# A change to a kernel

A Trainium2 kernel in raw Bass. Each change is traced through the code before it is run; then its result is given, and at the end why.

## The inputs

From the reference program:

~~~python
kernel_name = 'mk_decoder_postln_d1_seqx_r2_14f615'
~~~

The reference program's inputs, by name, type and shape:

~~~text
x: float32 [16, 512, 512]
ctx_1024: float32 [16, 512, 512]
L0_attn_Wqkv: float32 [1536, 512]
L0_attn_bqkv: float32 [1536]
L0_attn_Wproj: float32 [512, 512]
L0_attn_bproj: float32 [512]
L0_attn_scale: float32 []
L0_xattn_wqg: float32 [512]
L0_xattn_bqg: float32 [512]
L0_xattn_wkg: float32 [512]
L0_xattn_bkg: float32 [512]
L0_xattn_wvg: float32 [512]
L0_xattn_bvg: float32 [512]
L0_xattn_wql: float32 [512]
L0_xattn_bql: float32 [512]
L0_xattn_wkl: float32 [512]
L0_xattn_bkl: float32 [512]
L0_xattn_wvl: float32 [512]
L0_xattn_bvl: float32 [512]
L0_xattn_wp: float32 [512]
L0_xattn_bp: float32 [512]
L0_ffn_Wr: float32 [512, 8]
L0_ffn_br: float32 [8]
L0_ffn_W1: float32 [8, 512, 2048]
L0_ffn_b1: float32 [8, 2048]
L0_ffn_W2: float32 [8, 2048, 512]
L0_ffn_b2: float32 [8, 512]
~~~

## The kernel

This version passes the check below. Parts that the changes do not touch are left out, as marked.

~~~python
import concourse.bass as bass
from concourse import mybir
from contextlib import ExitStack
F32 = mybir.dt.float32
F32R = mybir.dt.float32r
U32 = mybir.dt.uint32
ALU = mybir.AluOpType
ACT = mybir.ActivationFunctionType
AX = mybir.AxisListType
P = 128
NB = 16
T = 512
C = 512
CC = C // P
TT = T // P
HD = 32
NH = C // HD
XH = 4
DFF = 2048
# ... lines 20 to 25 stand in the diff
def need(eng, sem, batch, per, upto):
    if isinstance(batch, int):
        if batch * per + upto <= 0:
            return
        eng.wait_ge(sem, min(batch * per + upto, NB * per))
    else:
        eng.wait_ge(sem, batch * per + upto)
def need_alone(eng, sem, batch, per, upto, const_sem, const):
    if not isinstance(batch, int):
        eng.wait_ge(const_sem, const)
    need(eng, sem, batch, per, upto)
def staged(eng, body):
    for i in range(3):
        body(i)
# ... lines 40 to 43 left out
def inside(b):
    return not isinstance(b, int) or 0 <= b < NB
def mixers(nc, d, idx, x2_dram, x2_stored):
    with ExitStack() as ctx:
        def sb(name, shape, dt=F32):
            return ctx.enter_context(nc.sbuf_tensor(name, shape, dt))
        def sem(name):
            return ctx.enter_context(nc.semaphore(name))
        w = {"hi": sb("w_hi", [P, 4, CC, C], F32R), "lo": sb("w_lo", [P, 4, CC, C], F32R)}
        WK, WV, WQ, WPROJ = range(4)
        rows = sb("rows", [P, 9, C])
        WKG, BKG, WKL, BKL, WVG, BVG, WVL, BVL, BPROJ = range(9)
        cols = sb("cols", [P, 6, XH])
        WQG, BQG, WQL, BQL, WP, BP = range(6)
        b_qkv = sb("b_qkv", [P, 3 * CC])
        sb_qkv = sb("sb_qkv", [P, 3 * CC])
        scale = sb("scale", [P, 1])
        wr = sb("wr", [P, CC, NE])
        br = sb("br", [1, NE])
# ... lines 63 to 69 stand in the diff
        wp2 = sb("wp2", [P, XH])
        xT_raw = sb("xT_raw", [P, CC, T])
        xT_hi = sb("xT_hi", [P, CC, T], F32R)
        xT_lo = sb("xT_lo", [P, CC, T], F32R)
        e_k, r_k = sb("e_k", [P, T]), sb("r_k", [P, T])
        e_q, r_q = sb("e_q", [P, T]), sb("r_q", [P, T])
        k_sum, kv_sum, q = sb("k_sum", [P, T]), sb("kv_sum", [P, T]), sb("q", [P, T])
# ... lines 77 to 84 stand in the diff
        x2 = sb("x2", [P, TT, C])
        c_col = sb("c_col", [P, XH])
        diag = sb("diag", [P, XH, P])
        s_x = sb("s_x", [P, XH])
        s_q = sb("s_q", [P, 2, XH])
        s_a = sb("s_a", [P, 2, XH, P])
        neg_max = sb("neg_max", [P, 2, XH])
        neg_scaled = sb("neg_scaled", [P, 2, XH])
        e_sum = sb("e_sum", [P, 2, XH])
        e_rec = sb("e_rec", [P, 2, XH])
        e_rec2 = sb("e_rec2", [P, 2, XH])
        a_v = sb("a_v", [P, 2, XH, P])
        junk_v = sb("junk_v", [P, 2, P])
        k_const = sb("k_const", [P, 2, XH])
        k_all, k_all2 = sb("k_all", [P, XH]), sb("k_all2", [P, XH])
        aT = sb("aT", [P, XH, P])
        const_b = sb("const_b", [P, C])
        x_sum = sb("x_sum", [P, 2, C])
        m_col = sb("m_col", [P, CC])
        logits = sb("logits", [1, NE])
        top = sb("top", [1, NE])
        found = sb("found", [1, NE], U32)
        stats = sb("stats", [P, 2, TT, 6])
        mv = sb("mv", [P, 2, TT, 2])
        var_e, rstd, m_r, shift = (sb(n, [P, 2, TT]) for n in ("var_e", "rstd", "m_r", "shift"))
        bank = [ctx.enter_context(nc.psum_tensor(f"bank{i}", [P, 512], F32)) for i in range(8)]
        K_BANK, V_BANK, Q_BANK, DEN_BANK, G_BANK, C_BANK = bank[0], bank[1], bank[2], bank[3], bank[6], bank[7]
# ... lines 112 to 124 stand in the diff
        xhi_done, xlo_done = sem("xhi_done"), sem("xlo_done")
        k_mm, v_mm, q_mm = sem("k_mm"), sem("v_mm"), sem("q_mm")
        ek_done, eq_done = sem("ek_done"), sem("eq_done")
        k_done, kv_done, kc_done = sem("k_done"), sem("kv_done"), sem("kc_done")
        kvc_done, q_done, qk_done, num_done = sem("kvc_done"), sem("q_done"), sem("qk_done"), sem("num_done")
        den_mm, den_max, rden_done, rb_mm = sem("den_mm"), sem("den_max"), sem("rden_done"), sem("rb_mm")
        y_done, yhi_done, ylo_done = sem("y_done"), sem("yhi_done"), sem("ylo_done")
        proj_mm, xb_done, res1_done = sem("proj_mm"), sem("xb_done"), sem("res1_done")
        st_done = [sem("st1_done"), sem("st2_done")]
        mv_done = [sem("mv1_done"), sem("mv2_done")]
        ve_done = [sem("ve1_done"), sem("ve2_done")]
        rstd_done = [sem("rstd1_done"), sem("rstd2_done")]
        mr_done = [sem("mr1_done"), sem("mr2_done")]
        shift_done = [sem("shift1_done"), sem("shift2_done")]
        x1_done, x2_done = sem("x1_done"), sem("x2_done")
        g_mm, sx_mm, c_mm = sem("g_mm"), sem("sx_mm"), sem("c_mm")
        csum_done, diag_done, sx_done, sq_done = sem("csum_done"), sem("diag_done"), sem("sx_done"), sem("sq_done")
        sc_done = sem("sc_done")
        max_done, nmax_done = sem("max_done"), sem("nmax_done")
        exp_done = sem("exp_done")
        rec_done, rec2_done = sem("rec_done"), sem("rec2_done")
        av_done = sem("av_done")
        asum_done, kall_done, kall2_done, diag2_done = (sem(n) for n in ("asum_done", "kall_done", "kall2_done", "diag2_done"))
        aT_mm, kb_mm, aT_done, kb_done, x1c_done = (sem(n) for n in ("aT_mm", "kb_mm", "aT_done", "kb_done", "x1c_done"))
        out_mm, res2_done = sem("out_mm"), sem("res2_done")
        mean_mm, mcol_done, route_mm, logit_done, top_done, idx_done = (
            sem(n) for n in ("mean_mm", "mcol_done", "route_mm", "logit_done", "top_done", "idx_done"))
        found_done = sem("found_done")
# ... lines 153 to 159 stand in the diff
            sp.dma_start(w_raw[WK], d["w_attn"][WK]).then_inc(w_in[WK], 16)
            sp.dma_start(w_raw[WV], d["w_attn"][WV]).then_inc(w_in[WV], 16)
            sp.dma_start(cols[:, :, :], d["cols"]).then_inc(small_in, 16)
            sp.dma_start(b_qkv[:, :], d["b_qkv"]).then_inc(small_in, 16)
            sp.dma_start(scale[:, :], d["scale"].broadcast_to([P, 1])).then_inc(small_in, 16)
            sp.dma_start(w_raw[WQ], d["w_attn"][WQ]).then_inc(w_in[WQ], 16)
            sp.dma_start(w_raw[WPROJ], d["w_attn"][WPROJ]).then_inc(w_in[WPROJ], 16)
            sp.dma_start(rows[:, :, :], d["rows"].broadcast_to([P, 9, C])).then_inc(consts_in, 16)
            sp.dma_start(wr[:, :, :], d["wr"]).then_inc(consts_in, 16)
            sp.dma_start(br[:, :], d["br"]).then_inc(consts_in, 16)
            def step(i):
                a, b, c, e = i, i - 1, i - 2, i - 3
                if inside(i + 1):
                    need(sp, xhi_done, a, 1, 1)
# ... lines 174 to 176 left out
                    need(sp, out_mm, c, TT, TT)
                    need(sp, csum_done, c, XH, XH)
                    sp.dma_start(ctx_T[:, :, :], dyn(d["ctxT"], b)).then_inc(ctxT_in, 16)
                if inside(c):
                    need(sp, x2_done, c, TT, TT)
                    sp.dma_start(dyn(x2_dram, c), x2[:, :, :]).then_inc(x2_stored, 16)
                if inside(a):
                    need(sp, x1_done, b, TT, TT)
                    sp.dma_start(x_tok[:, :, :], dyn(d["x_tok"], a)).then_inc(xtok_in, 16)
                if inside(a):
                    need(sp, g_mm, b, 1, 1)
                    sp.dma_start(ctx_tok[:, :, :], dyn(d["ctx_tok"], a)).then_inc(ctx_in, 16)
            staged(sp, step)
# ... lines 190 to 208 stand in the diff
            pool.wait_ge(consts_in, 16 * 3)
            def rstd_of(n, b):
                need(pool, mv_done[n], b, TT, TT)
                need(pool, x1_done if n == 0 else x2_done, b - 1, TT, TT)
                pool.tensor_tensor(var_e[:, n, :], mv[:, n, :, 1], ln_eps[:, :], ALU.add).then_inc(ve_done[n], 1)
                need(pool, ve_done[n], b, 1, 1)
                pool.tensor_tensor(rstd[:, n, :], var_e[:, n, :], half[:, :], ALU.pow).then_inc(rstd_done[n], 1)
                need(pool, rstd_done[n], b, 1, 1)
                pool.tensor_tensor(m_r[:, n, :], mv[:, n, :, 0], rstd[:, n, :], ALU.mult).then_inc(mr_done[n], 1)
                need(pool, mr_done[n], b, 1, 1)
                pool.tensor_tensor(shift[:, n, :], m_r[:, n, :], minus[:, :], ALU.mult).then_inc(shift_done[n], 1)
            def tile_sum(n, b, x, x_done, used, done):
                need(pool, x_done, b, TT, TT)
                need(pool, used, b - 1, 1, 1)
                pool.tensor_tensor(x_sum[:, n, :], x[:, 0, :], x[:, 1, :], ALU.add).then_inc(done, 1)
                for t in range(2, TT):
                    need(pool, done, b, TT - 1, t - 1)
                    pool.tensor_tensor(x_sum[:, n, :], x_sum[:, n, :], x[:, t, :], ALU.add).then_inc(done, 1)
            def step(i):
                b, c = i - 1, i - 2
                if inside(b):
                    need(pool, xtok_in, b, 16, 16)
                    pool.tensor_tensor(x_tok[:, :, :], x_tok[:, :, :],
                                       rows[:, BPROJ:BPROJ + 1, :].broadcast_to([P, TT, C]), ALU.add).then_inc(xb_done, 1)
# ... lines 233 to 236 left out
                if inside(c):
                    need(pool, kall2_done, c, 1, 1)
                    need(pool, c_mm, c, 1, 1)
                    pool.tensor_tensor(diag[:, :, :], ident[:, :].unsqueeze(1).broadcast_to([P, XH, P]),
                                       k_all2[:, :].unsqueeze(2).broadcast_to([P, XH, P]), ALU.mult).then_inc(diag2_done, 1)
# ... lines 242 to 244 left out
                    for t in range(TT):
                        pool.tensor_tensor(x1[:, t, :], x1[:, t, :], const_b[:, :], ALU.add).then_inc(x1c_done, 1)
                if inside(b):
                    need(pool, csum_done, b, XH, XH)
                    need(pool, kb_mm, c, 1, 1)
                    pool.tensor_tensor(diag[:, :, :], ident[:, :].unsqueeze(1).broadcast_to([P, XH, P]),
                                       c_col[:, :].unsqueeze(2).broadcast_to([P, XH, P]), ALU.mult).then_inc(diag_done, 1)
# ... lines 252 to 254 left out
                if inside(b):
                    tile_sum(0, b, x1, x1_done, sx_mm, xsum_done)
# ... lines 257 to 260 left out
        def _(act):
            def split_weights(n):
                act.wait_ge(w_in[n], 16)
                act.activation(w["hi"][:, n, :, :].rearrange("p t n -> p (t n)"), w_raw[n], ACT.Copy).then_inc(w_hi_done, 1)
# ... lines 265 to 276 left out
            def split_x(b):
                need(act, xT_in, b, 16, 16)
                need(act, q_mm, b - 1, CC, CC)
                act.activation(xT_hi[:, :, :], xT_raw[:, :, :], ACT.Copy).then_inc(xhi_done, 1)
            def normalise(n, b):
                need(act, shift_done[n], b, 1, 1)
                if n == 0:
                    need(act, res2_done, b - 1, TT, TT)
                src, dst, done = ((x_tok, x1, x1_done), (x2, x2, x2_done))[n]
                for t in range(TT):
                    act.activation(dst[:, t, :], src[:, t, :], ACT.Identity, bias=shift[:, n, t:t + 1],
                                   scale=rstd[:, n, t:t + 1]).then_inc(done, 1)
            split_x(0)
            for n in range(3):
                split_weights(n)
            act.wait_ge(preset, 4)
            def exps(c, v):
                need(act, nmax_done, c, 2, v + 1)
                need(act, av_done, c - 1, 4 * XH, 4 * XH)
                for h in range(XH):
                    act.activation(s_a[:, v, h, :], s_a[:, v, h, :], ACT.Exp, bias=neg_scaled[:, v, h:h + 1],
                                   scale=XSCALE, accum_out=e_sum[:, v, h:h + 1]).then_inc(exp_done, 1)
# ... lines 299 to 315 stand in the diff
                    need(act, proj_mm, c, TT, TT)
                    for cc in range(CC):
                        need(act, y_done, b, CC, cc + 1)
                        act.activation(y_hi[:, cc, :], y[:, cc, :], ACT.Copy).then_inc(yhi_done, 1)
                if inside(a):
                    features(a, 0, (1,))
                if isinstance(a, int) and a == 0:
                    split_weights(WPROJ)
                if inside(a):
                    features(a, 1, (0,))
                if inside(c):
                    exps(c, 0)
                if inside(c):
# ... lines 329 to 332 left out
                if inside(c):
                    need(act, aT_mm, c, 1, 1)
                    need(act, out_mm, c - 1, TT, TT)
                    act.activation(aT[:, :, :], g_ps, ACT.Copy).then_inc(aT_done, 1)
                    need(act, kb_mm, c, 1, 1)
                    need(act, csum_done, b - 1, XH, XH)
                    act.activation(const_b[:, :], C_BANK[:, :], ACT.Copy).then_inc(kb_done, 1)
                if inside(a):
                    features(a, 2, (1,))
                if inside(b):
# ... lines 343 to 345 left out
                    for h in range(XH):
                        need(act, csum_done, b, XH, h)
                        act.activation(const_b[:, :], ctx_T[:, h, :], ACT.Copy,
# ... lines 349 to 361 left out
        def _(dve):
            def presets():
                dve.wait_ge(small_in, 16 * 3)
                dve.tensor_scalar(sb_qkv[:, :], b_qkv[:, :], scale[:, 0:1], None, ALU.mult).then_inc(preset, 1)
                dve.tensor_scalar(nbq[:, 0, :], cols[:, BQG, :], float(T), None, ALU.mult).then_inc(preset, 1)
                dve.tensor_scalar(nbq[:, 1, :], cols[:, BQL, :], float(T), None, ALU.mult).then_inc(preset, 1)
                dve.tensor_scalar(wp2[:, :], cols[:, WP, :], 2.0, None, ALU.mult).then_inc(preset, 1)
# ... lines 369 to 374 left out
            def keys(a, cc):
                need(dve, ek_done, a, 2 * CC, 2 * cc + 2)
                need(dve, qk_done, a, CC, cc)
                dve.scalar_tensor_tensor(k_sum[:, :], e_k[:, :], 1.0, r_k[:, :], ALU.min, ALU.add).then_inc(k_done, 1)
            def values(a, cc):
                need(dve, v_mm, a, CC, cc + 1)
                need(dve, k_done, a, CC, cc + 1)
                need(dve, num_done, a, CC, cc)
                dve.scalar_tensor_tensor(kv_sum[:, :], V_BANK[:, :], b_qkv[:, 2 * CC + cc:2 * CC + cc + 1],
                                         k_sum[:, :], ALU.add, ALU.mult).then_inc(kv_done, 1)
                need(dve, kv_done, a, CC, cc + 1)
                dve.tensor_tensor_scan(k_sum[:, :], k_sum[:, :], k_sum[:, :], 0.0, ALU.add, ALU.bypass).then_inc(kc_done, 1)
                dve.tensor_tensor_scan(kv_sum[:, :], kv_sum[:, :], kv_sum[:, :], 0.0, ALU.add, ALU.bypass).then_inc(kvc_done, 1)
            def queries(a, cc):
                need(dve, eq_done, a, 2 * CC, 2 * cc + 2)
                dve.scalar_tensor_tensor(q[:, :], e_q[:, :], 1.0, r_q[:, :], ALU.min, ALU.add).then_inc(q_done, 1)
# ... lines 391 to 393 left out
                dve.tensor_tensor(qk[:, cc, :], q[:, :], k_sum[:, :], ALU.mult).then_inc(qk_done, 1)
            def numerator(a, cc):
# ... lines 396 to 398 left out
                dve.tensor_tensor(y[:, cc, :], q[:, :], kv_sum[:, :], ALU.mult).then_inc(num_done, 1)
            def residual(n, b, t):
                mm, res, done, src, dst = ((proj_mm, x_tok, res1_done, x_tok, x_tok),
                                           (out_mm, x1, res2_done, x1, x2))[n]
# ... lines 403 to 409 left out
                ps = WIDE[t % 2]
                dve.tensor_tensor(dst[:, t, :], ps[:, :], src[:, t, :], ALU.add).then_inc(done, 1)
            def statistics(n, b, tiles):
                done = (res1_done, res2_done)[n]
                x = (x_tok, x2)[n]
                for t in tiles:
                    need(dve, done, b, TT, t + 1)
                    need(dve, mv_done[n], b - 1, TT, TT)
                    dve.bn_stats(stats[:, n, t, :], x[:, t, :]).then_inc(st_done[n], 1)
            def moments(n, b):
                for t in range(TT):
                    need_alone(dve, st_done[n], b, TT, t + 1, preset, 4)
                    if t == 0:
# ... lines 423 to 430 stand in the diff
                need(dve, sq_done, c, 3, 2)
                dve.tensor_tensor(s_q[:, :, :], s_q[:, :, :], nbq[:, :, :], ALU.add).then_inc(sq_done, 1)
            def row(n):
                return rows[:, n, :].rearrange("p (h e) -> p h e", h=XH)
            def per_channel(col):
                return col.unsqueeze(2).broadcast_to([P, XH, P])
            def scores_inner(c):
                need(dve, g_mm, c, 1, 1)
                need(dve, c_mm, c, 1, 1)
                need(dve, av_done, c - 1, 4 * XH, 4 * XH)
                for v, (wq, bq) in enumerate(((WQG, BQG), (WQL, BQL))):
                    dve.tensor_tensor(s_a[:, v, :, :], g_ps, per_channel(cols[:, wq, :]), ALU.mult).then_inc(sc_done, 1)
                    dve.tensor_tensor(a_v[:, v, :, :], c_ps, per_channel(cols[:, bq, :]), ALU.mult).then_inc(sc_done, 1)
            def scores_outer(c):
                need(dve, sc_done, c, 12, 4)
                for v in range(2):
                    dve.tensor_tensor(s_a[:, v, :, :], s_a[:, v, :, :], a_v[:, v, :, :], ALU.add).then_inc(sc_done, 1)
                for v, wk in enumerate((WKG, WKL)):
                    need(dve, sc_done, c, 12, 5 + v)
                    dve.tensor_tensor(s_a[:, v, :, :], s_a[:, v, :, :], row(wk), ALU.mult).then_inc(sc_done, 1)
            def scores_bias(c):
                need(dve, sq_done, c, 3, 3)
                need(dve, sc_done, c, 12, 6)
                for v, bk in enumerate((BKG, BKL)):
                    dve.tensor_tensor(a_v[:, v, :, :], row(bk), per_channel(s_q[:, v, :]), ALU.mult).then_inc(sc_done, 1)
            def scores_max(c):
                for v in range(2):
                    need(dve, sc_done, c, 12, 9 + v)
                    dve.tensor_tensor(s_a[:, v, :, :], s_a[:, v, :, :], a_v[:, v, :, :], ALU.add).then_inc(sc_done, 1)
                for v in range(2):
                    need(dve, sc_done, c, 12, 11 + v)
                    dve.reduce_max(neg_max[:, v, :], s_a[:, v, :, :], AX.X).then_inc(max_done, 1)
                for v in range(2):
                    need(dve, max_done, c, 2, v + 1)
                    dve.tensor_scalar(neg_scaled[:, v, :], neg_max[:, v, :], -XSCALE, None, ALU.mult).then_inc(nmax_done, 1)
            def weigh(c, v):
                pairs = ((WVG, BVG), (WVL, BVL))
                need(dve, exp_done, c, 2 * XH, (v + 1) * XH)
                dve.reciprocal(e_rec[:, v, :], e_sum[:, v, :]).then_inc(rec_done, 1)
                need(dve, rec_done, c, 2, v + 1)
                dve.tensor_tensor(e_rec2[:, v, :], e_rec[:, v, :], wp2[:, :], ALU.mult).then_inc(rec2_done, 1)
# ... lines 472 to 474 left out
                for h in range(XH):
                    need(dve, av_done, c, 4 * XH, 2 * XH * v + max(h - 1, 0))
                    dve.scalar_tensor_tensor(junk_v[:, h % 2, :], s_a[:, v, h, :], e_rec2[:, v, h:h + 1],
                                             rows[:, bv, h * P:h * P + P],
                                             ALU.mult, ALU.mult, accum_out=k_const[:, v, h:h + 1]).then_inc(av_done, 1)
                for h in range(XH):
                    dve.scalar_tensor_tensor(a_v[:, v, h, :], s_a[:, v, h, :], e_rec2[:, v, h:h + 1],
                                             rows[:, wv, h * P:h * P + P], ALU.mult, ALU.mult).then_inc(av_done, 1)
                    if v == 1 and h == 0:
                        need(dve, av_done, c, 4 * XH, 3 * XH)
                        dve.tensor_tensor(k_all[:, :], k_const[:, 0, :], k_const[:, 1, :], ALU.add).then_inc(kall_done, 1)
                    if v == 1 and h == 1:
                        need(dve, kall_done, c, 1, 1)
                        need(dve, diag2_done, c - 1, 1, 1)
                        dve.tensor_tensor(k_all2[:, :], k_all[:, :], cols[:, BP, :], ALU.add).then_inc(kall2_done, 1)
                if v == 1:
                    need(dve, av_done, c, 4 * XH, 4 * XH)
                    dve.tensor_tensor(a_v[:, 0, :, :], a_v[:, 0, :, :], a_v[:, 1, :, :], ALU.add).then_inc(asum_done, 1)
            def choose(c):
                need(dve, route_mm, c, 1, 1)
                dve.tensor_tensor(logits[:, :], route_ps, br[:, :], ALU.add).then_inc(logit_done, 1)
# ... lines 496 to 500 left out
                dve.tensor_copy(idx[0:1, c:c + 1] if isinstance(c, int) else idx[0:1, bass.ds(c, 1)],
                                found[:, 0:1]).then_inc(idx_done, 1)
            def split_x(b):
                need(dve, xhi_done, b, 1, 1)
                need(dve, q_mm, b - 1, CC, CC)
                dve.tensor_tensor(xT_lo[:, :, :], xT_raw[:, :, :], xT_hi[:, :, :].bitcast(F32), ALU.subtract).then_inc(xlo_done, 1)
            split_x(0)
            split_weights(WK)
            split_weights(WV)
            presets()
            split_weights(WQ)
            dve.wait_ge(w_lo_done, 3)
            def times_reciprocal(b, cc):
                need(dve, rb_mm, b, CC, cc + 1)
                need(dve, num_done, b, CC, cc + 1)
                dve.tensor_tensor(y[:, cc, :], y[:, cc, :], WIDE[cc % 2][:, :], ALU.mult).then_inc(y_done, 1)
            def step(i):
# ... lines 518 to 545 stand in the diff
                    queries(a, 0)
                    numerator(a, 0)
                if isinstance(a, int) and a == 0:
                    split_weights(WPROJ)
                if inside(a):
                    keys(a, 1)
                    values(a, 1)
                if inside(e):
                    choose(e)
                if inside(c):
                    weigh(c, 0)
                if inside(a):
                    queries(a, 1)
                    numerator(a, 1)
                if inside(c):
                    weigh(c, 1)
                if inside(a):
                    keys(a, 2)
                    values(a, 2)
# ... lines 565 to 588 left out
                if inside(a):
                    keys(a, 3)
                    values(a, 3)
# ... lines 592 to 598 left out
        def _(pe):
            def product(out, pairs, done):
                n = 0
                for (ah, al), (bh, bl) in pairs:
                    for lhsT, rhs in ((ah, bh), (ah, bl), (al, bh)):
                        last = pe.matmul(out, lhsT, rhs, start=(n == 0), stop=(n == 3 * len(pairs) - 1))
                        n += 1
                last.then_inc(done, 1)
            PARTS = {"k": (WK, K_BANK, k_mm, ek_done, 2), "v": (WV, V_BANK, v_mm, kv_done, 1), "q": (WQ, Q_BANK, q_mm, eq_done, 2)}
            def qkv(a, cc, which):
                part, ps, done, free, per = PARTS[which]
                if isinstance(a, int) and a == 0 and cc == 0:
                    pe.wait_ge(w_lo_done, part + 1)
                if cc == 0:
                    need(pe, xhi_done, a, 1, 1)
                    need(pe, xlo_done, a, 1, 1)
                need(pe, free, a, per * CC, per * cc)
                es = slice(cc * P, cc * P + P)
                product(ps[:, :], [((w["hi"][:, part, j, es], w["lo"][:, part, j, es]), (xT_hi[:, j, :], xT_lo[:, j, :]))
                                   for j in range(CC)], done)
            def project(b, t):
                ts = slice(t * P, t * P + P)
                product(WIDE[t % 2][:, :], [((y_hi[:, j, ts], y_lo[:, j, ts]), (w["hi"][:, WPROJ, j, :], w["lo"][:, WPROJ, j, :]))
                                            for j in range(CC)], proj_mm)
            def step(i):
                a, b, c, e = i, i - 1, i - 2, i - 3
                if inside(a):
                    qkv(a, 0, "k")
                if inside(b):
                    need(pe, qk_done, b, CC, CC)
                    if isinstance(b, int) and b == 0:
# ... lines 630 to 636 stand in the diff
                            last = pe.matmul(DEN_BANK[s * SEG:s * SEG + SEG, 0:P], head_sum[:, cc, :], qk[:, cc, s * P:s * P + P],
                                             start=(cc == 0), stop=(cc == CC - 1))
# ... lines 639 to 676 stand in the diff
                    qkv(a, 2, "v")
                if inside(b):
                    need(pe, yhi_done, b, CC, CC)
                    need(pe, ylo_done, b, CC, CC)
                    need(pe, y_done, b, CC, CC)
                    project(b, 0)
                    project(b, 1)
                if inside(c):
                    need(pe, asum_done, c, 1, 1)
                    for h in range(XH):
                        last = pe.transpose(G_BANK[:, h * P:h * P + P], a_v[:, 0, h, :], ident[:, :])
                    last.then_inc(aT_mm, 1)
                    need(pe, diag2_done, c, 1, 1)
                    pe.matmul(c_ps, ones[:, :], diag[:, :, :], start=True, stop=True).then_inc(kb_mm, 1)
                if inside(a):
                    qkv(a, 2, "q")
                if inside(c):
                    need(pe, aT_done, c, 1, 1)
                    need(pe, ctxT_in, c, 16, 16)
                    for t in range(TT):
                        if t < 2:
                            need(pe, res1_done, b, TT, t + 1)
                        else:
                            need(pe, res2_done, c, TT, t - 1)
                        for h in range(XH):
                            last = pe.matmul(WIDE[t % 2][:, h * P:h * P + P], ctx_T[:, h, t * P:t * P + P], aT[:, h, :],
                                             start=True, stop=True)
                        last.then_inc(out_mm, 1)
                if inside(b):
                    for t in (2, 3):
                        need(pe, res1_done, b, TT, t - 1)
                        need(pe, res2_done, c, TT, t + 1)
                        project(b, t)
                if inside(a):
                    for which in "kvq":
                        qkv(a, 3, which)
                if inside(b):
                    need(pe, diag_done, b, 1, 1)
                    need(pe, kb_done, c, 1, 1)
                    pe.matmul(c_ps, ones[:, :], diag[:, :, :], start=True, stop=True).then_inc(c_mm, 1)
                if inside(b):
# ... lines 718 to 720 left out
                    for h in range(XH):
                        hs = slice(h * P, h * P + P)
                        for t in range(TT):
                            last = pe.matmul(g_ps[:, h, :], x1[:, t, hs], ctx_tok[:, t, hs], start=(t == 0), stop=(t == TT - 1))
                    last.then_inc(g_mm, 1)
            staged(pe, step)
def dyn(ap, b):
    return ap[b] if isinstance(b, int) else ap[bass.ds(b, 1)].rearrange("a p t n -> p (a t) n")
def experts(nc, d, idx, x2_dram, out):
    with ExitStack() as ctx:
        def sb(name, shape, dt=F32):
            return ctx.enter_context(nc.sbuf_tensor(name, shape, dt))
        def sem(name):
            return ctx.enter_context(nc.semaphore(name))
# ... lines 735 to 738 left out
        raw = sb("raw", [P, NR, 2 * C])
        w_hi, w_lo = sb("we_hi", [P, NW, 2 * C], F32R), sb("we_lo", [P, NW, 2 * C], F32R)
        x_res = [sb(f"x_res{i}", [P, TT, C]) for i in range(2)]
        xT_hi = [sb(f"x2T_hi{i}", [P, CC, T], F32R) for i in range(2)]
        xT_lo = [sb(f"x2T_lo{i}", [P, CC, T], F32R) for i in range(2)]
        hid = sb("hid", [P, 2, T])
        h_hi, h_lo = sb("h_hi", [P, NR, T], F32R), sb("h_lo", [P, NR, T], F32R)
        b1 = sb("b1", [P, 2, FC])
        b2 = sb("b2", [P, 2, C])
        ident = sb("ident_e", [P, P])
        half, ln_eps, minus = (sb(n, [P, TT]) for n in ("half_e", "ln_eps_e", "minus_e"))
        stats, mv = sb("stats_e", [P, TT, 6]), sb("mv_e", [P, TT, 2])
        var_e, rstd, m_r, shift = (sb(n, [P, TT]) for n in ("var_f", "rstd_f", "m_r_f", "shift_f"))
        acc = [ctx.enter_context(nc.psum_tensor(f"acc{t}", [P, C], F32)) for t in range(TT)]
        h_ps = [ctx.enter_context(nc.psum_tensor(f"h_ps{i}", [P, T], F32)) for i in range(2)]
        t_ps = [ctx.enter_context(nc.psum_tensor(f"t_ps{i}", [P, T], F32)) for i in range(2)]
        made = sem("made_e")
# ... lines 756 to 779 left out
        def w_wait(eng, b, f):
            if isinstance(b, int) and f >= FC:
                b, f = b + 1, f - FC
            eng.wait_ge(w_in[f % NR], b * (16 * FC // NR) + 16 * (f // NR + 1))
        def after_last(b, f):
            return isinstance(b, int) and b * FC + f >= NB * FC
        @block.sync
        def _(sp):
            sp.dma_start(x_res[0][:, :, :], x2_dram[0]).then_inc(x_in[0], 16)
            def step(b, parity):
# ... lines 790 to 793 left out
                sp.dma_start(b2[:, parity, :], d["b2"][bass.ds(e, 1), :].broadcast_to([P, C])).then_inc(b_in[parity], 16)
# ... lines 795 to 811 left out
        def _(pool):
            pool.memset(ident[:, :], 0.0).then_inc(made, 1)
            pool.memset(half[:, :], -0.5).then_inc(made, 1)
            pool.memset(ln_eps[:, :], EPS_LN).then_inc(made, 1)
            pool.memset(minus[:, :], -1.0).then_inc(made, 1)
            pool.wait_ge(made, 4)
            pool.affine_select(out=ident[:, :], in_=ident[:, :], compare_op=ALU.not_equal, fill=1.0, base=0,
                               pattern=[[-1, P]], channel_multiplier=1).then_inc(made, 1)
            def step(b, parity):
                need(pool, tr_mm, b, CC, CC)
                b_wait(pool, b, parity)
                pool.tensor_tensor(x_res[parity][:, :, :], x_res[parity][:, :, :],
                                   b2[:, parity:parity + 1, :].broadcast_to([P, TT, C]), ALU.add).then_inc(xb_done, 1)
                need(pool, mv_done, b, TT, TT)
                need(pool, norm_done, b - 1, TT, TT)
                pool.tensor_tensor(var_e[:, :], mv[:, :, 1], ln_eps[:, :], ALU.add).then_inc(ve_done, 1)
                need(pool, ve_done, b, 1, 1)
                pool.tensor_tensor(rstd[:, :], var_e[:, :], half[:, :], ALU.pow).then_inc(rstd_done, 1)
                need(pool, rstd_done, b, 1, 1)
                pool.tensor_tensor(m_r[:, :], mv[:, :, 0], rstd[:, :], ALU.mult).then_inc(mr_done, 1)
                need(pool, mr_done, b, 1, 1)
                pool.tensor_tensor(shift[:, :], m_r[:, :], minus[:, :], ALU.mult).then_inc(shift_done, 1)
            paired(pool, step)
        @block.scalar
        def _(act):
            def split_w(b, f):
# ... lines 838 to 841 left out
                act.activation(w_hi[:, f % NW, :], raw[:, f % NR, :], ACT.Copy).then_inc(whi_done, 1)
            def split_x(b, parity, j):
                need(act, tr_mm, b, CC, j + 1)
                need(act, up_mm, b - 2, FC, FC)
                act.activation(xT_hi[parity][:, j, :], t_ps[j % 2][:, :], ACT.Copy).then_inc(xhi_done, 1)
# ... lines 847 to 872 left out
        def _(dve):
# ... lines 874 to 888 left out
            def step(b, parity):
# ... lines 890 to 901 left out
                for t in range(TT):
# ... lines 903 to 908 left out
                    dve.tensor_tensor(x, acc[t][:, :], x, ALU.add).then_inc(res_done, 1)
            def statistics(b, parity, tiles):
# ... lines 911 to 918 left out
                for t in range(TT):
                    need_alone(dve, st_done, b, TT, t + 1, made, 5)
# ... lines 921 to 926 left out
        def _(pe):
            pe.wait_ge(made, 5)
            def transpose_x(b, parity, j):
                pe.wait_ge(x_in[parity], (b - parity) * 8 + 16)
                need(pe, xlo_done, b, CC, j - 1)
                for t in range(TT):
                    last = pe.transpose(t_ps[j % 2][:, t * P:t * P + P], x_res[parity][:, t, j * P:j * P + P], ident[:, :])
                last.then_inc(tr_mm, 1)
            for j in range(CC):
                transpose_x(0, 0, j)
            def up(b, parity, f):
# ... lines 938 to 943 left out
                for j in range(CC):
                    js = slice(j * P, j * P + P)
                    for wx, xx in ((w_hi, xT_hi), (w_hi, xT_lo), (w_lo, xT_hi)):
                        last = pe.matmul(h_ps[f % 2][:, :], wx[:, s, js], xx[parity][:, j, :], start=(n == 0), stop=(n == 3 * CC - 1))
                        n += 1
                last.then_inc(up_mm, 1)
            def down(b, f):
# ... lines 951 to 953 left out
                for t in range(TT):
                    ts = slice(t * P, t * P + P)
                    if f == 0:
                        need(pe, res_done, b - 1, TT, t + 1)
                    for n, (hx, wx) in enumerate(((h_hi, w_hi), (h_hi, w_lo), (h_lo, w_hi))):
                        last = pe.matmul(acc[t][:, :], hx[:, s, ts], wx[:, sw, C:], start=(f == 0 and n == 0),
                                         stop=(f == FC - 1 and n == 2))
                    if f == FC - 1 and t < TT - 1:
                        last.then_inc(acc_mm, 1)
                last.then_inc(down_mm, 1)
# ... lines 964 to 973 left out
def build(nc, d, out):
    x2_dram = nc.dram_tensor("x2_scratch", [NB, P, TT, C], F32, kind="Internal").ap()
# ... lines 976 to 980 left out
def kernel(**inputs):
# ... lines 982 to 985 left out
    def tokens(x):
        return x.reshape(NB, TT, P, C).transpose(0, 2, 1, 3)
    def channels(x):
        return x.transpose(0, 2, 1).reshape(NB, CC, P, T).transpose(0, 2, 1, 3)
    def column(v):
        return v.reshape(-1, P).T
    def weights(w):
        return w.T.reshape(CC, P, -1).transpose(1, 0, 2)
# ... lines 994 to 996 left out
    w1 = g["L0_ffn_W1"].reshape(NE, CC, P, FC, P).transpose(0, 3, 2, 1, 4).reshape(NE, FC, P, C)
    w2 = g["L0_ffn_W2"].reshape(NE, FC, P, C)
# ... lines 999 to 1021 left out
    out = nc.dram_tensor("out_dram", (NB, P, TT, C), F32, kind="ExternalOutput").ap()
# ... lines 1023 to 1025 left out
    return got.transpose(0, 2, 1, 3).reshape(NB, T, C)
~~~

## The check

Each version is built for the chip and then run in the instruction-level simulator with its race detector on. The run must end, and the outputs must be finite and agree with the reference within bounds. A version can fail by a data race, a semaphore race, a deadlock, NaN or inf, wrong values, a read of memory that it has not written, or a refusal by the build. The simulator fills memory that was never written with NaN and refuses most reads of bytes that still belong to an earlier tile.

## Change 1, to the kernel above

~~~diff
--- before.py
+++ after.py
@@ -20,6 +20,7 @@
 FC = DFF // P
 NE = 8
 SEG = P // TT
+SUM = 32
 EPS_DEN = 0.001
 EPS_LN = 1e-05
 XSCALE = float(C) ** -0.5
@@ -63,7 +64,8 @@
         ident = sb("ident", [P, P])
         ones = sb("ones", [P, P])
         head_sum = sb("head_sum", [P, CC, SEG])
-        head_all = sb("head_all", [P, CC, P])
+        head_all = sb("head_all", [P, CC, P], F32R)
+        low_rows = sb("low_rows", [P, 1])
         half = sb("half", [P, TT])
         ln_eps, minus = sb("ln_eps", [P, TT]), sb("minus", [P, TT])
         nbq = sb("nbq", [P, 2, XH])
@@ -77,8 +79,8 @@
         qk = sb("qk", [P, CC, T])
         y = sb("y", [P, CC, T])
         y_hi, y_lo = sb("y_hi", [P, CC, T], F32R), sb("y_lo", [P, CC, T], F32R)
-        den, rden = sb("den", [P, P]), sb("rden", [P, P])
-        rden_all = sb("rden_all", [P, T])
+        den, rden = sb("den", [P, P], F32R), sb("rden", [P, P])
+        rden_all = sb("rden_all", [P, T], F32R)
         x_tok = sb("x_tok", [P, TT, C])
         x1 = sb("x1", [P, TT, C])
         ctx_tok, ctx_T = sb("ctx_tok", [P, TT, C]), sb("ctx_T", [P, CC, T])
@@ -112,13 +114,14 @@
         WIDE = [bank[4], bank[5]]
         den_ps = DEN_BANK[:, 0:P]
         route_ps = DEN_BANK[0:1, 0:NE]
-        mean_ps, sx_ps = (WIDE[n][:, :].rearrange("p (h e) -> p h e", h=XH) for n in range(2))
+        sx_ps, mean_ps = (DEN_BANK[:, n:n + XH * SUM].rearrange("p (h e) -> p h e", h=XH) for n in (P, P + XH * SUM))
         g_ps = G_BANK[:, :].rearrange("p (h e) -> p h e", h=XH)
         c_ps = C_BANK[:, :].rearrange("p (h e) -> p h e", h=XH)
         w_in = [sem(f"w_in{n}") for n in range(4)]
         w_hi_done, w_lo_done = sem("w_hi_done"), sem("w_lo_done")
         w_raw = [buf[:, :, :].rearrange("p t n -> p (t n)") for buf in (y, qk, x1, x2)]
         small_in, consts_in = sem("small_in"), sem("consts_in")
+        masks_done = sem("masks_done")
         made = sem("made")
         preset = sem("preset")
         xT_in, xtok_in, ctx_in, ctxT_in = sem("xT_in"), sem("xtok_in"), sem("ctx_in"), sem("ctxT_in")
@@ -153,7 +156,9 @@
         xsum_done, x2sum_done = sem("xsum_done"), sem("x2sum_done")
         rall_done = sem("rall_done")
         block = ctx.enter_context(nc.Block())
-        MADE = 11 + 2 * TT
+        MADE = 12 + 5 * TT
+        head_mask = s_a[:, 0, :, :]
+        zeros = s_a[:, 1, :, :].rearrange("p h e -> p (h e)")
         @block.sync
         def _(sp):
             sp.dma_start(xT_raw[:, :, :], d["xT"][0]).then_inc(xT_in, 16)
@@ -190,19 +195,25 @@
             sp.wait_ge(x2_stored, 16 * NB)
         @block.gpsimd
         def _(pool):
-            for m, value in ((ident, 0.0), (ones, 1.0), (half, -0.5), (ln_eps, EPS_LN), (minus, -1.0), (rden_all, 0.0)):
+            for m, value in ((ident, 0.0), (ones, 1.0), (half, -0.5), (ln_eps, EPS_LN), (minus, -1.0), (low_rows, 0.0)):
                 pool.memset(m[:, :], value).then_inc(made, 1)
             pool.memset(head_sum[:, :, :], 1.0).then_inc(made, 1)
-            pool.memset(head_all[:, :, :], 1.0).then_inc(made, 1)
+            pool.memset(head_mask, 1.0).then_inc(made, 1)
+            pool.memset(zeros, 0.0).then_inc(made, 1)
+            twice = head_sum[:, :, :].rearrange("p t (r h) -> p t r h", r=2)
             masks = [(ident[:, :], ALU.not_equal, 1.0, 0, [[-1, P]], 1),
-                     (head_sum[:, :, :], ALU.is_ge, 0.0, 0, [[P, CC], [-HD, SEG]], 1),
-                     (head_sum[:, :, :], ALU.is_ge, 0.0, HD - 1, [[-P, CC], [HD, SEG]], -1)]
+                     (twice, ALU.is_ge, 0.0, 0, [[P, CC], [0, 2], [-HD, NH]], 1),
+                     (twice, ALU.is_ge, 0.0, HD - 1, [[-P, CC], [0, 2], [HD, NH]], -1)]
             for s in range(TT):
-                part = head_all[s * SEG:s * SEG + SEG, :, :]
-                masks += [(part, ALU.is_ge, 0.0, 0, [[P, CC], [1, P]], -HD),
-                          (part, ALU.is_ge, 0.0, HD - 1, [[-P, CC], [-1, P]], HD)]
+                rows_s = slice(s * SEG, s * SEG + SEG)
+                part = head_mask[rows_s]
+                masks += [(part, ALU.is_ge, 0.0, -C + HD - 1, [[-P, CC], [-1, P]], HD),
+                          (part, ALU.is_ge, 1.0, -1, [[-P, CC], [-1, P]], HD),
+                          (part, ALU.is_ge, 0.0, HD - 1, [[-P, CC], [-1, P]], HD),
+                          (part, ALU.is_ge, 0.0, C, [[P, CC], [1, P]], -HD),
+                          (low_rows[rows_s, :], ALU.is_ge, -1.0, NH - 1, [[0, 1]], -1)]
             for n, (m, op, fill, base, pattern, step_p) in enumerate(masks):
-                pool.wait_ge(made, 8 + n)
+                pool.wait_ge(made, 9 + n)
                 pool.affine_select(out=m, in_=m, compare_op=op, fill=fill, base=base, pattern=pattern,
                                    channel_multiplier=step_p).then_inc(made, 1)
             pool.wait_ge(made, MADE)
@@ -299,17 +310,26 @@
             def step(i):
                 a, b, c, e = i, i - 1, i - 2, i - 3
                 if inside(b):
-                    need(act, rden_done, b, 1, 1)
+                    if isinstance(b, int) and b == 0:
+                        act.wait_ge(made, MADE)
+                        act.activation(head_all[:, :, :], head_mask, ACT.Copy).then_inc(masks_done, 1)
+                        act.activation(rden_all[:, :], zeros, ACT.Copy).then_inc(masks_done, 1)
+                        act.wait_ge(masks_done, 2)
+                    need(act, rden_done, b, 3, 3)
                     need(act, rb_mm, b - 1, CC, CC)
-                    if isinstance(b, int):
-                        act.wait_ge(made, MADE)
                     for s in range(TT):
                         rows_s = slice(s * SEG, s * SEG + SEG)
                         act.activation(rden_all[rows_s, s * P:s * P + P], rden[rows_s, :], ACT.Copy).then_inc(rall_done, 1)
                 if inside(e):
                     need(act, mean_mm, e, 1, 1)
+                    if inside(c):
+                        need(act, sx_mm, c, 1, 1)
                     need(act, route_mm, e - 1, 1, 1)
                     act.activation(m_col[:, :], mean_ps[:, :, 0], ACT.Copy, scale=1.0 / T).then_inc(mcol_done, 1)
+                if inside(c):
+                    need(act, sx_mm, c, 1, 1)
+                    need(act, sq_done, c - 1, 3, 2)
+                    act.activation(s_x[:, :], sx_ps[:, :, 0], ACT.Copy).then_inc(sx_done, 1)
                 if inside(a):
                     features(a, 0, (0,))
                 if inside(b):
@@ -423,8 +443,6 @@
                         need(dve, shift_done[n], b - 1, 1, 1)
                     dve.bn_aggr(mv[:, n, t, :], stats[:, n, t, :]).then_inc(mv_done[n], 1)
             def token_sums(c):
-                need(dve, sx_mm, c, 1, 1)
-                dve.tensor_copy(s_x[:, :], sx_ps[:, :, 0]).then_inc(sx_done, 1)
                 need(dve, sx_done, c, 1, 1)
                 dve.tensor_tensor(s_q[:, 0, :], s_x[:, :], cols[:, WQG, :], ALU.mult).then_inc(sq_done, 1)
                 dve.tensor_tensor(s_q[:, 1, :], s_x[:, :], cols[:, WQL, :], ALU.mult).then_inc(sq_done, 1)
@@ -518,28 +536,31 @@
                 a, b, c, e = i, i - 1, i - 2, i - 3
                 if isinstance(c, int) and c == 0:
                     dve.wait_ge(consts_in, 16 * 3)
+                    dve.wait_ge(masks_done, 2)
                 if inside(c):
                     scores_inner(c)
                 if inside(b):
                     need(dve, den_mm, b, 1, 1)
                     need(dve, rall_done, b - 1, TT, TT)
-                    dve.tensor_scalar(den[:, :], den_ps, EPS_DEN, None, ALU.max).then_inc(den_max, 1)
+                    dve.tensor_scalar(den[:, :].bitcast(F32), den_ps, EPS_DEN, None, ALU.max).then_inc(den_max, 1)
                     need(dve, den_max, b, 1, 1)
-                    dve.reciprocal(rden[:, :], den[:, :]).then_inc(rden_done, 1)
+                    dve.reciprocal(rden[:, :], den[:, :].bitcast(F32)).then_inc(rden_done, 1)
+                    need(dve, rden_done, b, 3, 1)
+                    dve.tensor_copy(den[:, :], rden[:, :]).then_inc(rden_done, 1)
+                    need(dve, rden_done, b, 3, 2)
+                    dve.scalar_tensor_tensor(rden[:, :], den[:, :].bitcast(F32), low_rows[:, 0:1], rden[:, :],
+                                             ALU.mult, ALU.add).then_inc(rden_done, 1)
                 if inside(c):
                     scores_outer(c)
+                if inside(b):
+                    for cc in range(CC):
+                        times_reciprocal(b, cc)
+                if inside(a):
+                    keys(a, 0)
+                    values(a, 0)
+                if inside(c):
                     token_sums(c)
                     scores_bias(c)
-                if inside(b):
-                    times_reciprocal(b, 0)
-                    times_reciprocal(b, 1)
-                if inside(a):
-                    keys(a, 0)
-                if inside(b):
-                    times_reciprocal(b, 2)
-                    times_reciprocal(b, 3)
-                if inside(a):
-                    values(a, 0)
                 if inside(c):
                     scores_max(c)
                 if inside(a):
@@ -630,7 +651,9 @@
                         pe.wait_ge(made, MADE)
                         pe.wait_ge(consts_in, 16 * 3)
                         pe.wait_ge(w_lo_done, 4)
+                        pe.wait_ge(masks_done, 2)
                     need(pe, logit_done, b - 3, 1, 1)
+                    need(pe, sx_done, b - 2, 1, 1)
                     need(pe, den_max, b - 1, 1, 1)
                     for s in range(TT):
                         for cc in range(CC):
@@ -639,38 +662,35 @@
                     last.then_inc(den_mm, 1)
                 if inside(a):
                     qkv(a, 0, "v")
+                if inside(b):
+                    need(pe, rall_done, b, TT, TT)
+                    need(pe, res1_done, c, TT, TT)
+                    need(pe, res2_done, e, TT, TT)
+                    for cc in range(CC):
+                        if cc >= 2:
+                            need(pe, y_done, b, CC, cc - 1)
+                        pe.matmul(WIDE[cc % 2][:, :], head_all[:, cc, :], rden_all[:, :], start=True, stop=True).then_inc(rb_mm, 1)
+                if inside(b):
+                    need(pe, den_max, b, 1, 1)
                 if inside(e):
                     need(pe, x2sum_done, e, TT - 1, TT - 1)
-                    need(pe, res1_done, c, TT, TT)
-                    need(pe, res2_done, e, TT, TT)
                     for j in range(CC):
-                        last = pe.matmul(mean_ps[:, j, :], x_sum[:, 1, j * P:j * P + P], ones[:, :], start=True, stop=True)
+                        last = pe.matmul(mean_ps[:, j, :], x_sum[:, 1, j * P:j * P + P], ones[:, 0:SUM], start=True, stop=True)
                     last.then_inc(mean_mm, 1)
                 if inside(c):
                     need(pe, xsum_done, c, TT - 1, TT - 1)
-                    need(pe, res1_done, c, TT, TT)
-                    need(pe, res2_done, e, TT, TT)
                     for h in range(XH):
-                        last = pe.matmul(sx_ps[:, h, :], x_sum[:, 0, h * P:h * P + P], ones[:, :], start=True, stop=True)
+                        last = pe.matmul(sx_ps[:, h, :], x_sum[:, 0, h * P:h * P + P], ones[:, 0:SUM], start=True, stop=True)
                     last.then_inc(sx_mm, 1)
-                if inside(b):
-                    need(pe, rall_done, b, TT, TT)
-                    for cc in range(CC):
-                        if cc == 0:
-                            need(pe, mcol_done, c - 1, 1, 1)
-                        elif cc == 1:
-                            need(pe, sx_done, b - 1, 1, 1)
-                        else:
-                            need(pe, y_done, b, CC, cc - 1)
-                        pe.matmul(WIDE[cc % 2][:, :], head_all[:, cc, :], rden_all[:, :], start=True, stop=True).then_inc(rb_mm, 1)
+                if inside(a):
+                    qkv(a, 0, "q")
                 if inside(e):
                     need(pe, mcol_done, e, 1, 1)
-                    need(pe, den_max, b, 1, 1)
+                    need(pe, sx_done, c, 1, 1)
                     for j in range(CC):
                         last = pe.matmul(route_ps, m_col[:, j:j + 1], wr[:, j, :], start=(j == 0), stop=(j == CC - 1))
                     last.then_inc(route_mm, 1)
                 if inside(a):
-                    qkv(a, 0, "q")
                     for which in "kvq":
                         qkv(a, 1, which)
                     qkv(a, 2, "k")
~~~

### Trace

1. The diff, hunk by hunk.
   - `SUM = 32` is added.
   - `head_all` becomes F32R and `low_rows` [P,1] is new. `den` and `rden_all` become F32R.
   - `sx_ps` and `mean_ps` move from `WIDE` (banks 4, 5) into `DEN_BANK` (bank 3). `masks_done` is a new semaphore.
   - `MADE` becomes 12+5·TT. `head_mask` and `zeros` alias `s_a`. The Pool masks are rewritten.
   - ACT builds `head_all` and `rden_all`, and takes over the `s_x` copy.
   - DVE loses the copy, gains two `rden` steps, and reorders token sums and reciprocals.
   - PE waits on `masks_done` and `sx_done`. The broadcast matmuls move ahead of the sums, and q0 moves ahead of the route.

2. Counts for `made`. There are six memsets in the loop, then `head_sum`, `head_mask` and `zeros`, which makes 9. Masks number 3 + 5·4 = 23. The total of 32 equals `MADE` = 12 + 20. Mask n waits for `9 + n`, so each sees all earlier ones complete.

3. Do the masks hold the right values? With ch = 128cc+e and p local to a 32-row slice, the first keeps 1 where ch ≤ 32(p−16)+31, so rows p<16 become all 0 (32·15−481 = −1). The second fills 1 where ch ≥ 32p, which only touches p<16. The third zeroes ch > 32p+31, and the fourth zeroes ch < 32(p−16). Rows h and 16+h both end up as the indicator of head h. `low_rows` keeps 0 for 15−p ≥ 0 and holds −1 in rows 16 to 31. `twice` has three free dims [4,2,16] and a three-entry pattern; 2·16 = SEG = 32. `head_sum` therefore gives each denominator twice.

4. Arithmetic of `rden`. The reciprocal gives r, `tensor_copy(den, rden)` rounds it to F32R, and `den*low_rows + rden` leaves r in the low rows and r − round(r) in the upper rows. The F32R copy into `rden_all` gives the rounded part and the remainder, and the matmul with doubled indicator rows adds them. The product is near fp32 accuracy. Both matmul operands are F32R and both are written as F32R by ACT; `den` feeds no matmul.

5. Ordering inside that chain: `rden_done` now rises 3 per batch. DVE waits 3b+1 before overwriting `den`, then 3b+2 before the last step; ACT waits 3b+3. `need(dve, rall_done, b - 1, TT, TT)` precedes the next write of `den` and `rden`, and ACT's copies follow `rden_done` 3(b−1)+3, so the last read of `den` is also over.

6. Who writes the aliases before their reads? Pool writes `s_a`, and ACT at i=1 waits `made, MADE`, copies both, and waits `masks_done, 2` before writing its slices of `rden_all`. DVE's first write of `s_a` is `scores_inner(0)` at i=2, behind `dve.wait_ge(masks_done, 2)`. `low_rows` is first read by DVE after `den_mm` 1, which PE issued after `pe.wait_ge(made, MADE)`. PE reads `head_all` after `masks_done` 2. That covers every new name.

7. Is bank 3 now shared unsafely? The Trainium skill's PSUM page makes any two engines on one bank and quadrant a collision, whichever columns they touch. Columns are den 0–127, sx 128–255, mean 256–383, route 0–7. In a middle trip PE writes den(b), and DVE reads it and raises `den_max`. PE executes `need(pe, den_max, b, 1, 1)` before mean(e) and sx(c). ACT reads mean only after `mean_mm` and also `need(act, sx_mm, c, 1, 1)`, so PE is off the bank; then it reads sx. PE's route waits `mcol_done` and `sx_done`, and DVE reads `route_ps` after `route_mm`. The next den (b+1) waits `logit_done` of b−2 = e, `sx_done` of b−1 = c, and `den_max` of b. The ring is closed.

8. First and last trips of that ring. At i=1 only den runs. At i=2, sx(0) follows `den_max` 2, and at i=3 den waits `sx_done` 1. At i=NB+1 no den runs, so does mean(NB−2) overtake DVE's read of route(NB−3)? Mean waits `x2sum_done` for NB−2, which descends from `x2_done`, from the residual, and from `weigh`, which DVE issues after `choose(NB-3)` in step NB. The inner waits of `choose` are in lines left out. The old route matmul at this tail rested on that same chain, and mean now starts no earlier on it. At i=NB+2, `sx_done` for c=NB clamps to 16, already reached.

9. Zero regions: each sum is a single start/stop matmul, and the den groups run one after another within each quadrant. Clearing bits in bank 3 leaves data alone, so a finished den is neither added to nor lost.

10. Banks 4 and 5. The removed waits were `mcol_done` and `sx_done` for cc 0 and 1; those readers have left these banks. The broadcast now carries `res1_done` c and `res2_done` e, the previous step's project and out readers; cc 2 and 3 wait `y_done`. In the tail without b, out(NB−1) waits `res1_done` clamped to 64, and PE already waited for all of `res2_done` NB−2 in project(b,3). No unguarded reuse remains.

11. `s_x` changes its writer: ACT waits `sq_done` 3(c−1)+2, so both multiplies of the previous batch have read it; DVE waits `sx_done`. `m_col` keeps its `route_mm` wait.

12. Could the new order deadlock? ACT's first feature now sits behind `sx_mm` c. PE reaches sx after k0, den, v0 and the broadcasts. The broadcasts need `rall_done`, issued earlier on ACT, and `y_done`, from DVE instructions preceded by `scores_inner`, den and `scores_outer`, which need only previous-step results and this step's den. DVE's `keys(a, 0)` comes after `times_reciprocal`, so PE is not waiting on keys there. `xsum_done` c is from the previous Pool step. `token_sums` follows `values(a, 0)`; its `sx_done` needs only ACT's copy, ahead of features. At step 0, v0 and q0 have no such waits. The Pool line for `x2sum_done` is left out; PE already waited for it before the broadcasts in the old order, so moving it later adds no demand.

13. `scores_bias` writes `a_v` after `sc_done` 6, past the reads by the two adds; `scores_max` still waits 9 and 10.

14. Space and operands: the allocations shown add to 223,960 bytes per partition, 5,416 under 224 KiB, and growth is 4 bytes before padding. One semaphore is added. ACT and DVE operands in PSUM are fp32, and Pool touches SBUF only.

15. No step leaves a fault. The riskiest new access is ACT's reading of `mean_ps` and `sx_ps` in bank 3 beside PE's matmuls; it is closed by the `sx_mm` wait before the mean copy, by PE's `mcol_done` and `sx_done` waits before the route, and by `need(pe, sx_done, b - 2, 1, 1)` ahead of the next den. The remaining doubt is the unprinted Pool and `choose` lines. The forecast is a pass.

Verdict before the run: it passes the check (chance of passing: 86 in 100).

### Result

The version passed the check.

## Why change 1 passed

A near version failed with a data race:

~~~text
PsumBankConflict: PSUM bank conflict (core 0): Activation READ(bank3) and the earlier DVE READ(bank3) both use PSUM bank 3, partitions 0-31, and nothing orders them: the earlier instruction is DVE instruction #1611 and engine Activation is only synchronized with DVE instructions through #1608.
Prior Instruction I-2267 : DVE TensorCopy wait:S[sx_mm]>=15 out=[dt.float32@s_x_set:[[4, 128], [1, 4]]] in=[dt.float32@bank3_set+128:[[512, 128], [32, 4]]]  update:S[sx_done]++1
[cut]
~~~

From that version to this one:

~~~diff
--- before.py
+++ after.py
@@ -327,4 +327,8 @@
                     need(act, route_mm, e - 1, 1, 1)
                     act.activation(m_col[:, :], mean_ps[:, :, 0], ACT.Copy, scale=1.0 / T).then_inc(mcol_done, 1)
+                if inside(c):
+                    need(act, sx_mm, c, 1, 1)
+                    need(act, sq_done, c - 1, 3, 2)
+                    act.activation(s_x[:, :], sx_ps[:, :, 0], ACT.Copy).then_inc(sx_done, 1)
                 if inside(a):
                     features(a, 0, (0,))
@@ -440,6 +444,4 @@
                     dve.bn_aggr(mv[:, n, t, :], stats[:, n, t, :]).then_inc(mv_done[n], 1)
             def token_sums(c):
-                need(dve, sx_mm, c, 1, 1)
-                dve.tensor_copy(s_x[:, :], sx_ps[:, :, 0]).then_inc(sx_done, 1)
                 need(dve, sx_done, c, 1, 1)
                 dve.tensor_tensor(s_q[:, 0, :], s_x[:, :], cols[:, WQG, :], ALU.mult).then_inc(sq_done, 1)
~~~

The easiest place to break is bank 3. `sx_ps, mean_ps = (DEN_BANK[...` puts two sums there that once sat in `WIDE`, one bank each, so ACT could read one and DVE the other with no order between them.

The near version kept that split. DVE did `dve.tensor_copy(s_x[:, :], sx_ps[:, :, 0])` after `sx_mm`, and ACT copied `mean_ps` after `mean_mm` and `sx_mm`. Both wait on PE, and neither waits directly on the other. In a middle trip `keys(a, 0)`, ahead of `token_sums`, waits for `ek_done`; ACT's features, issued after the mean copy, appear to raise it (their body is left out), which would order the pair. At `sx_mm` 15 the step is i=16, where no `a` runs, so that order is missing. The message names I-2267, the DVE TensorCopy with `S[sx_mm]>=15` on bank 3, and an unordered Activation READ of bank 3, partitions 0-31. The Activation instruction is cut, but the mean copy is the only printed ACT read there: likely mean(13) beside sx(14).

The deciding rule is on the Trainium skill's PSUM page: two engines in one bank and quadrant collide, reads against reads included, whatever the columns. The message agrees.

Here `act.activation(s_x[:, :], sx_ps[:, :, 0], ACT.Copy)` follows the mean copy on one engine, so the pair is gone. PE stays out of the way through `need(pe, sx_done, c, 1, 1)` before the route and `need(pe, sx_done, b - 2, 1, 1)` before the next den; DVE reads the route only after `route_mm`. The pass was in the simulator; a chip was not run.

The trace in hindsight. Step 7 decided it: it states that columns do not matter and walks bank 3 with ACT reading mean and "then it reads sx". It does not say that moving the copy off DVE removes a read-read collision, and step 15 names only ACT "beside PE's matmuls" as the riskiest pair, so the near version's ACT-DVE pair went unnamed. Recounted: `made` 9 + 23 = 32, space 223,960 bytes, `sc_done` 6, and res1 clamped to 64 all hold. Step 8 rested partly on left-out lines of `choose`, and step 12 on a left-out Pool line; the result settles both for the simulator.

To carry over. When PSUM results that different engines read are packed into one bank and quadrant, check the readers against each other as well as against the matmuls: either order them or give both reads to one engine.
